# Decoder layer with self-attention, cross-attention and a gated expert feed-forward block

A Trainium2 kernel in raw Bass, and a series of changes to it. Each change is traced through the code, then its result is given.

The kernel walks 16 batch pairs in a software pipeline of 24 steps each, and `SIDE` and `parts` decide which self-attention, projection and normalisation pieces run beside the cross-attention of the current pair. PE writes cross-attention scores into `ps_b`, ACT takes two exponentials of them, and DVE's `probs_lo` subtracts the rounded part, so that each operand is held as a high and a low half. All side pieces share one PSUM bank, `side`: PE waits for every earlier `side_free` release before each piece, and ACT or DVE raises `side_free` when the piece has been read out. Pool splits the context tensors, adds residuals and computes the reciprocal deviations. Semaphore counts alone order the engines; after the pairs, a gate and an expert loop over four row blocks follow.

## The inputs

The reference program's inputs, by name, type and shape:

~~~text
x: float32 [32, 56, 128]
ctx_768: float32 [32, 1500, 96]
L0_attn_Wq: float32 [16, 8, 128]
L0_attn_Wk: float32 [4, 8, 128]
L0_attn_Wv: float32 [4, 8, 128]
L0_attn_Wp: float32 [128, 128]
L0_attn_bp: float32 [128]
L0_xattn_Wq: float32 [128, 512]
L0_xattn_Wk: float32 [96, 512]
L0_xattn_Wv: float32 [96, 512]
L0_xattn_Wo: float32 [512, 128]
L0_xattn_bo: float32 [128]
L0_ffn_gate_w: float32 [128, 8]
L0_ffn_w_gate: float32 [8, 128, 256]
L0_ffn_w_up: float32 [8, 128, 256]
L0_ffn_w_down: float32 [8, 256, 128]
L0_ffn_ws_gate: float32 [128, 256]
L0_ffn_ws_up: float32 [128, 256]
L0_ffn_ws_down: float32 [256, 128]
~~~

## The kernel

This version passes the check below. Parts that the changes do not touch are left out, as marked.

~~~python
from contextlib import ExitStack
import numpy as np
import concourse.bass as bass
from concourse import mybir
ALU = mybir.AluOpType
ACT = mybir.ActivationFunctionType
F32 = mybir.dt.float32
F32R = mybir.dt.float32r
BF16 = mybir.dt.bfloat16
U32 = mybir.dt.uint32
AX = mybir.AxisListType
B, T, C = 32, 56, 128
PT = 2 * T
PAIRS = B // 2
KV, CX = 1500, 96
KT, NT = 125, 12
CHUNK = 4 * KT
XH, XD = 8, 64
XR = XH * T
SH, SG, SJ, SD = 16, 4, 4, 8
EX, ED = 8, 256
FB = 448
NB = B * T // FB
PPB = FB // PT
EPS = 1e-5
S_SCALE = SD ** -0.5
X_SCALE = XD ** -0.5
MASKED = -1e30
MAX_ROW = 24
SIDE = [(0, "S8", "main"), (1, "S3", "second"), (2, "S3", "second"), (3, "S4", "second"),
        (5, "Y0", "post"), (6, "S5", "second"), (7, "Y1", "post"), (8, "S6", "second"),
        (9, "Y2", "post"), (10, "mrow", "main"), (11, "S7", "second"), (12, "S8", "second"),
        (13, "S0q", "first"), (14, "S0k", "first"), (15, "S1", "first"), (16, "S1", "first"),
        (17, "S1", "first"), (18, "S1", "first"), (19, "X2T", "post"), (20, "S2", "first"),
        (21, "S3", "first"), (22, "mrow", "second"), (23, "S3", "first")]
S0K_STEP = 14
S1_GROUP = {15: 0, 16: 1, 17: 2, 18: 3}
S3_GROUP = {21: 0, 23: 1, 1: 2, 2: 3}
Y_HEADS = {5: (0, 1, 2), 7: (3, 4, 5), 9: (6, 7)}
MAXIMA = {1: (0, 1), 2: (2, 3), 3: (4, 5), 4: (6,), 5: (7, 8), 6: (9,), 7: (10, 11),
          13: (0, 1), 14: (2,), 15: (3,), 16: (4,), 17: (5, 6), 18: (7,), 19: (8, 9), 20: (10, 11)}
SIDE_FIRST = (0, 8, 10, 12, 14, 20)
LOOP_FROM, LOOP_TO = 2, PAIRS - 2
def parts(i):
    if not isinstance(i, int):
        return {"main", "post", "second", "first"}
    return {name for name, lo, hi in (("main", 0, PAIRS), ("post", 1, PAIRS + 1),
                                      ("second", -1, PAIRS - 1), ("first", -2, PAIRS - 2))
            if lo <= i < hi}
def side_count(i, step):
    here = sum(1 for s, _, part in SIDE if s < step and part in parts(i))
    if not isinstance(i, int):
        return len(SIDE) * i + (side_count(LOOP_FROM, 0) - len(SIDE) * LOOP_FROM + here)
    return here + sum(1 for j in range(-2, i) for _, _, part in SIDE if part in parts(j))
def side_count_before(i, step):
    if isinstance(i, int):
        return side_count(i - 1, step)
    return side_count(i, 0) - sum(1 for s, _, _ in SIDE if s >= step)
SIDE_END = side_count(PAIRS + 1, 0)
SPLIT_STEPS = [(-2, 16), (-2, 23), (-1, 3)]
EXPERTS = (EX,) + tuple(range(EX))
UNITS = 2 * len(EXPERTS)
GATE_STEPS = 21
CONST_COLS = 128 + 3 + 2 * PT + EX
def bass_decoder_layer(nc, x_t, x_n, ctx_n, ctx_t, s_wq_t, s_wkv_t, s_wp_t, s_bias, x_wq_t, x_wk_t, x_wv_t,
                       x_wo, gate_w, w_gate, w_up, w_down, consts, out):
    with ExitStack() as ctx:
        def sb(name, shape, dt=F32):
            return ctx.enter_context(nc.sbuf_tensor(name, shape, dt))
        def ps(name, shape):
            return ctx.enter_context(nc.psum_tensor(name, shape, F32))
        def sem(name):
            return ctx.enter_context(nc.semaphore(name))
# ... lines 74 to 189 left out
        def bits(ap):
            return ap.bitcast(F32)
        def over(ap, shape):
            return ap.broadcast_to(shape)
        def iterate(eng, body, first, loop_from, loop_to, last):
            for i in range(first, loop_from):
                body(i)
            with eng.Fori(loop_from, loop_to) as i:
                body(i)
            for i in range(loop_to, last):
                body(i)
        def exists(n, count=B, first=0):
            return not isinstance(n, int) or first <= n < count
        def wait(eng, s, n):
            if not isinstance(n, int) or n > 0:
                eng.wait_ge(s, n)
        def take_wait(eng):
            if eng is nc.vector:
                nc.vector.memset(spare[:, 0:1], 0.0)
            else:
                taken[0] = taken[0] % 31 + 1
                nc.gpsimd.tensor_tensor(spare[:, taken[0]:taken[0] + 1], eps[:, 0:1], eps[:, 0:1], ALU.add)
        block = ctx.enter_context(nc.Block())
        @block.sync
        def _(sp):
# ... lines 215 to 229 left out
            def body(i):
                if isinstance(i, int) and i == -2:
                    sp.wait_ge(side_free, side_count(-2, S0K_STEP) + 1)
                    sp.dma_start(xt[:, :], x_t[:, PT:2 * PT]).then_inc(xt_ld, 16)
                    for n, src in ((1, w_up), (2, w_down)):
# ... lines 235 to 237 left out
                for s in range(2):
                    n = 2 * i + s
                    if exists(n + 2, first=1):
                        wait(sp, ctlo_set, 3 * (n + 1) + 3)
                        sp.dma_start(ct_raw[0:CX, 2, :], ctx_t[bass.ds((n + 2) * CX, CX), 2 * CHUNK:3 * CHUNK])\
# ... lines 243 to 246 left out
                    for c in range(2):
                        if exists(n + 3, first=1):
                            wait(sp, ctlo_set, 3 * (n + 2) + c + 1)
                            sp.dma_start(ct_raw[0:CX, c, :],
                                         ctx_t[bass.ds((n + 3) * CX, CX), c * CHUNK:(c + 1) * CHUNK])\
                              .then_inc(ct_ld[c], 16)
                        if c == 0 and exists(n + 2, first=1):
                            wait(sp, vlo_set, n + 2)
                            sp.dma_start(v_raw_t, ctx_n[bass.ds((n + 2) * KT, KT), :]
                                         .rearrange("p (t c) -> p t c", t=NT)).then_inc(v_ld, 16)
                    if s == 1 and exists(i + 3, PAIRS):
                        sp.wait_ge(side_free, side_count(i, S0K_STEP) + 1)
                        sp.dma_start(xt[:, :], x_t[:, bass.ds((i + 3) * PT, PT)]).then_inc(xt_ld, 16)
            iterate(sp, body, -2, LOOP_FROM, PAIRS - 3, PAIRS)
            def store(c):
                sp.wait_ge(out_set, PPB * (c + 1))
                sp.dma_start(out[bass.ds(c * FB, FB), :].rearrange("(q p) n -> p q n", p=PT),
                             out_s[:, :, :]).then_inc(out_st, 16)
            iterate(sp, store, 0, 0, NB, NB)
            sp.wait_ge(out_st, 16 * NB)
        @block.tensor
        def _(pe):
            mm = nc.tensor.matmul
            pe.wait_ge(xw_ld, 64)
            for h in range(XH):
                ins = mm(ps_b[0][:, h // 4, (h % 4) * CX:(h % 4 + 1) * CX], wq_f[:, h, :], wk_f[:, h, :],
                         start=True, stop=True)
            ins.then_inc(prod_full, 1)
            for h in range(XH):
                ins = mm(ps_b[1][0:CX, h // 4, (h % 4) * C:(h % 4 + 1) * C], wv_f[:, h, :], wo_f[:, h, :],
                         start=True, stop=True)
            ins.then_inc(prod_full, 1)
            def maxima(n, s, k):
                chunk, rows = k // 4, k % 4
                if k == 0:
                    pe.wait_ge(xq_hi_set, n + 1)
                if rows == 0:
                    pe.wait_ge(cthi_set, 3 * n + chunk + 1)
                wait(pe, a_max, 12 * n + k - 1)
                mm(ps_a[k % 2][0:PT, 0:CHUNK], xq_hi[0:CX, s, rows * PT:(rows + 1) * PT],
                   ct_hi[0:CX, s, chunk * CHUNK:(chunk + 1) * CHUNK], start=True, stop=True).then_inc(a_full, 1)
            def scores(i, s, t):
                n, u = 2 * i + s, t // 2
                if t == 0:
                    pe.wait_ge(side_free, (side_count(i, 10) if s else side_count_before(i, 22)) + 1)
                if t == 0 and isinstance(i, int) and i == 0 and s == 0:
                    pe.wait_ge(qk_set, 1)
                    pe.wait_ge(vo_set, 1)
                if t % 4 == 0:
                    pe.wait_ge(ctlo_set, 3 * n + t // 4 + 1)
                if t % 2 == 0:
                    wait(pe, plo_set, 6 * n + u - 1)
                dst = ps_b[u % 2][0:KT, t % 2, 0:XR]
                keys = slice(t * KT, (t + 1) * KT)
                mm(dst, ct_hi[:, s, keys], xq_hi[:, s, :], start=True, stop=False)
                mm(dst, ct_hi[0:CX, s, keys], xq_lo[:, s, :], start=False, stop=False)
                ins = mm(dst, ct_lo[:, s, keys], xq_hi[0:CX, s, :], start=False, stop=True)
                if t % 2:
                    ins.then_inc(b_full, 1)
            def sums(n, s, u, k):
                t = 2 * u + k
                if k == 0:
                    pe.wait_ge(plo_set, 6 * n + u + 1)
                if t == 0:
                    pe.wait_ge(vlo_set, n + 1)
                    wait(pe, u_set, n)
                mm(ps_u[0:CX + 1, 0:XR], v_hi[:, s, t, :], p_hi[u % 3][0:KT, k, :],
                   start=(t == 0), stop=False, skip_group_check=True)
                mm(ps_u[0:CX + 1, 0:XR], v_hi[:, s, t, :], p_lo[u % 3][0:KT, k, :],
# ... lines 316 to 320 left out
            def side_work(i, step, name):
                wait(pe, side_free, side_count(i, step))
                if name == "S0q":
                    pe.wait_ge(xt_ld, 16 * (i + 3))
                    if isinstance(i, int) and i == -2:
                        pe.wait_ge(pads_set, 6)
                    for j in range(SJ):
                        ins = mm(side[:, j * PT:(j + 1) * PT], wq_pad[:, j, :, :].rearrange("c g r -> c (g r)"),
                                 xt[:, :], start=True, stop=True)
                elif name == "S0k":
                    mm(side[:, 0:PT], wk_pad[:, :, :].rearrange("c g r -> c (g r)"), xt[:, :], start=True, stop=True)
                    ins = mm(side[0:PT, 128:128 + SG * SD], xt[:, :],
                             swkv[:, 1, :, :].rearrange("c g d -> c (g d)"), start=True, stop=True)
                elif name == "S1":
                    g = S1_GROUP[step]
                    if isinstance(i, int) and i == -2 and g == 0:
# ... lines 337 to 339 left out
                    for j in range(SJ):
                        ins = mm(side[0:PT, j * PT:(j + 1) * PT], q_s[32 * g:32 * g + 32, j * PT:(j + 1) * PT],
                                 k_s[32 * g:32 * g + 32, :], start=False, stop=(j == SJ - 1), skip_group_check=True)
                elif name == "S2":
                    for j in range(SJ):
                        ins = mm(side[:, j * PT:(j + 1) * PT], m_pl[0:PT, j, :], ident[0:PT, 0:PT],
                                 start=True, stop=True)
                elif name == "S3":
                    g = S3_GROUP[step]
                    mm(side[0:PT, 0:SJ * PT], ident_b[0:PT, :], mask_b[:, 1, :, :].rearrange("p j n -> p (j n)"),
                       start=True, stop=False, skip_group_check=True)
                    ins = mm(side[0:PT, 0:SJ * PT], k_s[32 * g:32 * g + 32, :], q_m[32 * g:32 * g + 32, :],
                             start=False, stop=True, skip_group_check=True)
                elif name == "S4":
                    for h in range(SH):
                        g, j = h // SJ, h % SJ
                        ins = mm(side[0:PT, h * (SD + 1):(h + 1) * (SD + 1)], p_s[0:PT, g, j * PT:(j + 1) * PT],
                                 v_s[:, g, :], start=True, stop=True)
                elif name == "S5":
                    ins = nc.tensor.transpose(side[:, 0:PT], o_s[:, :], ident[0:PT, 0:PT])
                elif name == "S6":
                    if isinstance(i, int) and i == -1:
                        pe.wait_ge(swp_ld, 16)
                    ins = mm(side[0:PT, 0:C], o_t[:, :], swp[:, :], start=True, stop=True)
                elif name == "S7":
                    pe.wait_ge(x1_set, i + 2)
                    ins = nc.tensor.transpose(side[:, 0:PT], x1[:, :], ident[0:PT, 0:PT])
                elif name == "S8":
                    s = 0 if step else 1
                    if isinstance(i, int) and i == -1:
                        pe.wait_ge(qk_set, 1)
# ... lines 371 to 405 left out
            iterate(pe, body, -2, LOOP_FROM, LOOP_TO, PAIRS + 1)
            pe.wait_ge(side_free, SIDE_END)
            pe.wait_ge(gw_lo_set, 1)
            for c in range(NB):
# ... lines 410 to 423 left out
            def weights_t():
                pe.wait_ge(gate_step, GATE_STEPS)
                for c in range(NB):
                    wait(pe, wt_set, c)
                    for q in range(PPB):
                        ins = nc.tensor.transpose(w_bank[0:2 * EX, q * PT:(q + 1) * PT], w_hl[:, c * PPB + q, :],
                                                  ident[0:PT, 0:PT])
                    ins.then_inc(wt_full, 1)
                pe.wait_ge(wt_set, NB)
# ... lines 433 to 472 left out
            def experts(c):
                for q in range(UNITS if exists(c, NB) else 8):
                    expert(c, q)
            iterate(pe, experts, 0, 2, NB, NB + 1)
        @block.scalar
        def _(act):
            act_f = nc.scalar.activation
            def copy(dst, src):
                return act_f(dst, src, ACT.Copy)
# ... lines 482 to 485 left out
            def split_weights(n):
                act.wait_ge(w_ld, 16 * (n + 1))
                copy(wsp[n][0][:, :], x_all[:, :]).then_inc(w_hi_set, 1)
            def exp_first(n, u):
                act.wait_ge(b_full, 6 * n + u + 1)
                wait(act, pv_done, 6 * n + u - 2)
                act_f(p_hi[u % 3][0:KT, :, :], ps_b[u % 2][0:KT, :, 0:XR], ACT.Exp, scale=X_SCALE).then_inc(exp_hi, 1)
            def exp_second(n, u):
                act.wait_ge(exp_hi, 6 * n + u + 1)
                b = ps_b[u % 2][0:KT, :, 0:XR]
                act_f(b, b, ACT.Exp, scale=X_SCALE).then_inc(exp_raw, 1)
            def side_work(i, step, name):
                if name in ("S4", "S6", "S1", "S2") or name[0] == "Y":
                    return
                act.wait_ge(side_full, side_count(i, step) + 1)
                if name == "S0q":
                    copy(q_hi[:, :], side[:, 0:SJ * PT]).then_inc(q_hi_set, 1)
                elif name == "S0k":
                    act_f(k_hi[:, :], side[:, 0:PT], ACT.Identity, bias=k_ones).then_inc(k_hi_set, 1)
                elif name == "S3":
                    act_f(p_s[0:PT, S3_GROUP[step], :], side[0:PT, 0:SJ * PT], ACT.Exp, scale=S_SCALE)\
                        .then_inc(side_free, 1)
                elif name == "S5":
                    copy(o_t[:, :], side[:, 0:PT]).then_inc(side_free, 1)
                elif name == "S7":
                    copy(x1t[:, :], side[:, 0:PT]).then_inc(side_free, 1)
                elif name == "S8":
                    copy(xq_hi[0:CX, 1 - step // 12, :], side[0:CX, 0:XR]).then_inc(xq_hi_set, 1)
                elif name == "mrow":
                    copy(xq_hi[CX:CX + 1, 1 - step // 12, :], side[CX:CX + 1, 0:XR]).then_inc(side_free, 1)
                elif name == "X2T":
                    copy(x2t[0][:, bass.ds((i - 1) * PT, PT)], side[:, 0:PT]).then_inc(x2t_hi_set, 1)
            def split_ct(n, s, c):
                act.wait_ge(ct_ld[c], 16 * (n + 1))
                wait(act, b_full, 6 * (n - 2) + 2 * c + 2)
                copy(ct_hi[0:CX, s, c * CHUNK:(c + 1) * CHUNK], ct_raw[0:CX, c, :]).then_inc(cthi_set, 1)
            def split_v(n, s, part):
                tiles = slice(part * 4, part * 4 + 4)
                if part == 0:
                    act.wait_ge(v_ld, 16 * (n + 1))
                    wait(act, pv_done, 6 * (n - 1))
                copy(v_hi[:, s, tiles, 0:CX], v_raw_t[:, tiles, :]).then_inc(vhi_set, 1)
            def save_sums(n, s):
                act.wait_ge(pv_done, 6 * (n + 1))
                copy(u_s[0:CX + 1, :, s * T:(s + 1) * T],
                     ps_u[0:CX + 1, 0:XR].rearrange("p (h t) -> p h t", h=XH)).then_inc(u_set, 1)
            def body(i):
                here = parts(i)
                for step in range(24):
# ... lines 535 to 539 left out
                    if t % 2 == 0:
                        if step == 0 and "post" in here:
                            exp_second(2 * i - 1, 5)
                        elif step and "main" in here:
                            exp_second(2 * i + (step - 1) // 12, (t // 2 - 1) % 6)
                    if step == 4 and "post" in here:
                        save_sums(2 * i - 1, 1)
                    if step == 16 and "main" in here:
                        save_sums(2 * i, 0)
                    for at, name, part in SIDE:
                        if at == step and part in here:
                            side_work(i, step, name)
                    n = 2 * i + s
# ... lines 553 to 566 left out
            def expert(c, q):
                e, half = EXPERTS[q // 2], q % 2
                n = UNITS * c + q
                if exists(c, NB):
# ... lines 571 to 577 left out
                    if e < EX and half == 0:
                        act.wait_ge(wb_full, EX * c + e + 1)
                        wait(act, weighted, 2 * (EX * c + e - 1))
                        copy(wgt_b[:, e % 2, :], ps_b[1][:, 0, 0:FB]).then_inc(wb_set, 1)
                if exists(c, NB) if q else exists(c, NB + 1, 1):
                    r = (q - 1) % UNITS
                    act.wait_ge(hid_set, n)
# ... lines 585 to 590 left out
            def experts(c):
                for q in range(UNITS if exists(c, NB) else 8):
                    expert(c, q)
            iterate(act, experts, 0, 2, NB, NB + 1)
        @block.vector
        def _(dve):
            tt, ts, stt, cp = nc.vector.tensor_tensor, nc.vector.tensor_scalar, nc.vector.scalar_tensor_tensor, \
                nc.vector.tensor_copy
            dve.wait_ge(cst_ld, 16)
            cp(ident_b[:, :], ident[:, 0:PT]).then_inc(masks_set, 1)
            for m in range(2):
                cp(mask_b[:, m, :, :], over(cst[0:PT, None, 131 + m * PT:131 + (m + 1) * PT], [PT, SJ, PT]))\
                    .then_inc(masks_set, 1)
            row_fill = nc.vector.memset
            row_fill(vo_prod[CX:CX + 1, :, 0:C], 0.0).then_inc(rows_set, 1)
            row_fill(vo_prod[CX:CX + 1, :, C:C + 1], 1.0).then_inc(rows_set, 1)
            row_fill(bits(ct_hi[CX:CX + 1, :, :]), 1.0).then_inc(rows_set, 1)
            dve.wait_ge(sw_ld, 32)
            dve.wait_ge(zeroed, 8)
            for r in range(3):
                cp(wq_pad[:, :, :, r * SD:(r + 1) * SD],
                   swq[:, :, :, :].rearrange("c g j d -> c j g d")).then_inc(pads_set, 1)
                cp(wk_pad[:, :, r * SD:(r + 1) * SD], swkv[:, 0, :, :]).then_inc(pads_set, 1)
            dve.wait_ge(prod_full, 2)
            cp(vo_prod[0:CX, :, 0:C], ps_b[1][0:CX, :, :].rearrange("p a (h c) -> p (a h) c", h=4)).then_inc(vo_set, 1)
            dve.wait_ge(gw_hi_set, 1)
            tt(gw_hl[1][:, :], gw[:, :], bits(gw_hl[0][:, :]), ALU.subtract).then_inc(gw_lo_set, 1)
            def split_weights(n):
                dve.wait_ge(w_hi_set, n + 1)
                tt(wsp[n][1][:, :], x_all[:, :], bits(wsp[n][0][:, :]), ALU.subtract).then_inc(w_split, 1)
            def lo_parts(i, step):
                if step == 0 and "post" in parts(i):
                    probs_lo(2 * i - 1, 5)
                elif step and "main" in parts(i):
                    probs_lo(2 * i + (step - 1) // 12, (step % 12 // 2 - 1) % 6)
            def maxima(n, k):
                dve.wait_ge(a_full, 12 * n + k + 1)
                nc.vector.tensor_reduce(mx[:, k % 4, k // 4:k // 4 + 1], ps_a[k % 2][0:PT, 0:CHUNK], AX.X,
                                        ALU.max).then_inc(a_max, 1)
                if k == 11:
                    dve.wait_ge(a_max, 12 * (n + 1))
                    nc.vector.tensor_reduce(negm[:, :], mx[:, :, :], AX.X, ALU.max, negate=True).then_inc(negm_set, 1)
            def probs_lo(n, u):
                dve.wait_ge(exp_raw, 6 * n + u + 1)
                tt(p_lo[u % 3][0:KT, :, :], ps_b[u % 2][0:KT, :, 0:XR], bits(p_hi[u % 3][0:KT, :, :]),
                   ALU.subtract).then_inc(plo_set, 1)
            def statistics(src, st, mv, n, st_set, mv_set):
                nc.vector.bn_stats(st[:, :], src[:, :]).then_inc(st_set, 1)
                dve.wait_ge(st_set, n)
                take_wait(nc.vector)
                nc.vector.bn_aggr(mv[:, :], st[:, :]).then_inc(mv_set, 1)
            def side_work(i, step, name):
                use = side_count(i, step)
                if name in ("S3", "S5", "S7", "mrow"):
                    return
                if name not in ("S0q", "S0k", "S8", "X2T"):
                    dve.wait_ge(side_full, use + 1)
                if name == "S0q":
                    dve.wait_ge(q_hi_set, i + 3)
                    stt(q_s[:, :], bits(q_hi[:, :]), q_part, side[:, 0:SJ * PT], ALU.mult, ALU.add)\
                        .then_inc(side_free, 1)
                elif name == "S0k":
                    dve.wait_ge(k_hi_set, i + 3)
                    stt(k_s[:, :], bits(k_hi[:, :]), k_part, side[:, 0:PT], ALU.mult, ALU.add)
                    cp(v_s[:, :, 0:SD], side[0:PT, 128:128 + SG * SD].rearrange("p (g d) -> p g d", g=SG))\
                        .then_inc(side_free, 1)
                elif name == "S1":
                    at = 32 * S1_GROUP[step] + MAX_ROW
                    nc.vector.tensor_reduce(m_pl[0:PT, :, at:at + 1],
                                            side[0:PT, 0:SJ * PT].rearrange("p (j n) -> p j n", j=SJ), AX.X, ALU.max,
                                            negate=True).then_inc(side_free, 1)
                elif name == "S2":
                    tt(q_m[:, :], side[:, 0:SJ * PT], bits(q_s[:, :]), ALU.add).then_inc(side_free, 1)
                elif name == "S4":
                    o = side[0:PT, 0:SH * (SD + 1)].rearrange("p (h d) -> p h d", h=SH)
                    nc.vector.reciprocal(rl_s[:, :], side[0:PT, SD:SH * (SD + 1):SD + 1]).then_inc(rl_set, 1)
                    dve.wait_ge(rl_set, i + 2)
                    tt(o_s[:, :].rearrange("p (h d) -> p h d", h=SH), o[:, :, 0:SD],
                       over(rl_s[:, :, None], [PT, SH, SD]), ALU.mult).then_inc(side_free, 1)
                elif name == "S6":
                    dve.wait_ge(xr_set, i + 2)
                    tt(r1[:, :], side[0:PT, 0:C], xr[:, :], ALU.add).then_inc(side_free, 1)
                elif name == "S8":
                    buffer = 1 - step // 12
                    dve.wait_ge(xq_hi_set, 2 * i + step // 12 + 2)
                    tt(xq_lo[:, buffer, :], side[0:CX, 0:XR], bits(xq_hi[0:CX, buffer, :]), ALU.subtract)\
                        .then_inc(side_free, 1)
                elif name[0] == "Y":
                    heads = Y_HEADS[step]
                    first, count = heads[0], len(heads)
                    if step == 5:
                        wait(dve, y_summed, 4 * (i - 1))
                    nc.vector.reciprocal(ry[:, 0:count], side[0:PT, C:count * (C + 1):C + 1]).then_inc(ry_set, 1)
                    dve.wait_ge(ry_set, 3 * (i - 1) + list(Y_HEADS).index(step) + 1)
                    tt(y_h[:, first:first + count, :],
                       side[0:PT, 0:count * (C + 1)].rearrange("p (h c) -> p h c", h=count)[:, :, 0:C],
                       over(ry[:, 0:count, None], [PT, count, C]), ALU.mult).then_inc(side_free, 1)
                elif name == "X2T":
                    dve.wait_ge(x2t_hi_set, i)
                    cols = bass.ds((i - 1) * PT, PT)
                    tt(x2t[1][:, cols], side[:, 0:PT], bits(x2t[0][:, cols]), ALU.subtract).then_inc(side_free, 1)
            def body(i):
                here = parts(i)
                for step in range(24):
                    s, t = step // 12, step % 12
                    if isinstance(i, int) and (i, step) in SPLIT_STEPS:
                        split_weights(SPLIT_STEPS.index((i, step)))
                    if t % 2 == 0 and step not in SIDE_FIRST:
                        lo_parts(i, step)
                    for at, name, part in SIDE:
                        if at == step and part in here:
                            side_work(i, step, name)
                    if step == 9 and "second" in here:
                        dve.wait_ge(side_free, side_count(i, 8) + 1)
                        statistics(r1, st1, mv1, i + 2, st1_set, mv1_set)
                    if step == 10 and "second" in here:
                        dve.wait_ge(rstd1_set, i + 2)
                        wait(dve, xb_set, i + 1)
                        ts(x1[:, :], r1[:, :], mv1[:, 0:1], rstd1[:, 1:2], ALU.subtract, ALU.mult).then_inc(x1_set, 1)
                    if step in SIDE_FIRST:
                        lo_parts(i, step)
                    if step == 15 and "post" in here:
                        dve.wait_ge(y_summed, 4 * i)
                        statistics(acc, st2, mv2, i, st2_set, mv2_set)
                    if step == 16 and "post" in here:
                        dve.wait_ge(rstd2_set, i)
                        wait(dve, x2_kept, i - 1)
                        ts(x2[:, :], acc[:, :], mv2[:, 0:1], rstd2[:, 1:2], ALU.subtract, ALU.mult).then_inc(x2_set, 1)
                    if ("second" if s else "main") in here:
                        for k in MAXIMA.get(step, ()):
                            maxima(2 * i + s + 1, k)
            iterate(dve, body, -2, LOOP_FROM, LOOP_TO, PAIRS + 1)
            steps = [0]
            def step(ins):
                steps[0] += 1
                ins.then_inc(gate_step, 1)
                dve.wait_ge(gate_step, steps[0])
            tt(sel, over(ident[0:2 * EX, 0:EX, None], [2 * EX, EX, 128]),
               over(ident[0:2 * EX, EX:2 * EX, None], [2 * EX, EX, 128]), ALU.add).then_inc(sel_set, 1)
            dve.wait_ge(side_full, SIDE_END + 1)
            logits = side[0:PT, 0:PAIRS * EX].rearrange("p (q e) -> p q e", q=PAIRS)
            full = [PT, PAIRS, EX]
            step(nc.vector.tensor_reduce(g1[:, 0, :], logits, AX.X, ALU.max, negate=True))
            step(tt(gt[:, 0, :, :], logits, over(g1[:, 0, :, None], full), ALU.add))
            dve.wait_ge(gate_exp, 1)
# ... lines 736 to 758 left out
            def expert(c, q):
                e = EXPERTS[q // 2]
                n = UNITS * c + q
                if exists(c, NB):
                    if e < EX:
                        dve.wait_ge(weighted, 2 * EX * c + q - 1)
                    else:
                        dve.wait_ge(silu_set, n + 1)
                    dve.wait_ge(up_full, n + 1)
                    wait(dve, hid_lo_set, n - 1)
                    tt(hid[:, q % 2, :], silu_s[:, q % 2, :], ps_b[0][:, q % 2, 0:FB], ALU.mult).then_inc(hid_set, 1)
                if exists(c, NB) if q else exists(c, NB + 1, 1):
                    r = (q - 1) % UNITS
                    dve.wait_ge(hid_hi_set, n)
# ... lines 773 to 793 left out
            def experts(c):
                for q in range(UNITS if exists(c, NB) else 8):
                    expert(c, q)
            iterate(dve, experts, 0, 2, NB, NB + 1)
        @block.gpsimd
        def _(pool):
            ptt, pcp, fill = nc.gpsimd.tensor_tensor, nc.gpsimd.tensor_copy, nc.gpsimd.memset
            for ap, value in ((wq_pad[:, :, :, :], 0.0), (wk_pad[:, :, :], 0.0), (m_pl[:, :, :], 0.0),
                              (v_s[:, :, :], 1.0), (eps[:, :], EPS), (nhalf[:, :], -0.5),
                              (vo_prod[0:CX, :, C:C + 1], 0.0), (bits(v_hi[:, :, :, CX:CX + 1]), 1.0)):
                fill(ap, value).then_inc(zeroed, 1)
            pool.wait_ge(zeroed, 8)
            def split_ct(n, s, c):
                cols = slice(c * CHUNK, (c + 1) * CHUNK)
                pool.wait_ge(cthi_set, 3 * n + c + 1)
                ptt(ct_lo[:, s, cols], ct_raw[0:CX, c, :], bits(ct_hi[0:CX, s, cols]), ALU.subtract)\
                    .then_inc(ctlo_set, 1)
            def split_v(n, s, part):
                tiles = slice(part * 4, part * 4 + 4)
                pool.wait_ge(vhi_set, 3 * n + part + 1)
                ins = ptt(v_lo[:, s, tiles, :], v_raw_t[:, tiles, :], bits(v_hi[:, s, tiles, 0:CX]), ALU.subtract)
                if part == 2:
                    ins.then_inc(vlo_set, 1)
            def rstd(out2, var, n, ve_set, done):
                width = out2[0].shape[-1]
                ptt(out2[0], var, eps[0:PT, 0:width], ALU.add).then_inc(ve_set, 1)
                pool.wait_ge(ve_set, n)
                ptt(out2[1], out2[0], nhalf[0:PT, 0:width], ALU.pow).then_inc(done, 1)
            def body(i):
                here = parts(i)
                for step in range(0 if isinstance(i, int) and i == -2 else 24):
                    s, t = step // 12, step % 12
                    n = 2 * i + s
                    if t == 0 and exists(n + 1):
                        split_ct(n + 1, 1 - s, 2)
                    if t in (4, 8) and exists(n + 2):
                        split_ct(n + 2, s, t // 4 - 1)
                    if t in (5, 7, 10) and exists(n + 1):
                        split_v(n + 1, 1 - s, (5, 7, 10).index(t))
                    if step == 3 and "second" in here:
                        if isinstance(i, int) and i == -1:
                            pool.wait_ge(bias_ld, 16)
                        pool.wait_ge(xn_ld, 16 * (i + 2))
                        wait(pool, mv1_set, i + 1)
                        ptt(xr[:, :], xn[:, :], bias2[:, 0, :], ALU.add).then_inc(xr_set, 1)
                    if step == 9 and "second" in here:
                        pool.wait_ge(mv1_set, i + 2)
                        rstd((rstd1[:, 0:1], rstd1[:, 1:2]), mv1[:, 1:2], i + 2, ve1_set, rstd1_set)
                    if step == 11 and "second" in here:
                        if isinstance(i, int) and i == -1:
                            pool.wait_ge(w_split, 3)
                        pool.wait_ge(x1_set, i + 2)
                        ptt(x_rows[:, bass.ds((i + 1) * C, C)], x1[:, :], bias2[:, 1, :], ALU.add).then_inc(xb_set, 1)
                    if step == 12 and "post" in here:
                        pool.wait_ge(side_free, side_count(i, 9) + 1)
                        for k, half in enumerate((4, 2, 1)):
                            ptt(y_h[:, 0:half, :], y_h[:, 0:half, :], y_h[:, half:2 * half, :], ALU.add)\
                                .then_inc(y_summed, 1)
                            pool.wait_ge(y_summed, 4 * (i - 1) + k + 1)
                        wait(pool, x2_set, i - 1)
                        ptt(acc[:, :], y_h[:, 0, :], x_rows[:, bass.ds((i - 1) * C, C)], ALU.add)\
                            .then_inc(y_summed, 1)
                    if step == 15 and "post" in here:
                        pool.wait_ge(mv2_set, i)
                        rstd((rstd2[:, 0:1], rstd2[:, 1:2]), mv2[:, 1:2], i, ve2_set, rstd2_set)
                    if step == 16 and "post" in here:
                        pool.wait_ge(x2_set, i)
                        take_wait(nc.gpsimd)
                        pcp(x_rows[:, bass.ds((i - 1) * C, C)], x2[:, :]).then_inc(x2_kept, 1)
            iterate(pool, body, -2, LOOP_FROM, LOOP_TO, PAIRS + 1)
            def expert(c, q):
                e, half = EXPERTS[q // 2], q % 2
                if exists(c, NB) and e < EX:
                    pool.wait_ge(silu_set, UNITS * c + q + 1)
                    pool.wait_ge(wb_set, EX * c + e + 1)
                    ptt(silu_s[:, q % 2, :], silu_s[:, q % 2, :], wgt_b[:, e % 2, :], ALU.mult).then_inc(weighted, 1)
                if q == 6 and exists(c, NB + 1, 1):
                    pool.wait_ge(mv3_set, c)
                    rstd((rstd3[:, 0, :], rstd3[:, 1, :]), mv3[:, :, 1], c, ve3_set, rstd3_set)
            def experts(c):
                for q in range(UNITS if exists(c, NB) else 8):
                    expert(c, q)
            iterate(pool, experts, 0, 2, NB, NB + 1)
def constants():
    cst = np.zeros((128, CONST_COLS), np.float32)
# ... lines 879 to 890 left out
def kernel(**inputs):
# ... lines 892 to 917 left out
    for name, value in arrays.items():
        value = np.ascontiguousarray(value)
        feeds["in_" + name] = value
        args.append(nc.dram_tensor("in_" + name, value.shape, mybir.dt.from_np(value.dtype), kind="ExternalInput").ap())
    out = nc.dram_tensor("out", (B * T, C), F32, kind="ExternalOutput").ap()
# ... lines 923 to 926 left out
~~~

## The check

Each version is built for the chip and then run in the instruction-level simulator with its race detector on. The run must end, and the outputs must be finite and agree with the reference within bounds. A version can fail by a data race (a PSUM bank conflict among them), a semaphore race, a deadlock, NaN or inf, wrong values, a read of memory that it has not written, or a refusal by the build. The simulator fills memory that was never written with NaN and refuses most reads of bytes that still belong to an earlier tile.

## Change 1, to the kernel above

~~~diff
--- before.py
+++ after.py
@@ -29,17 +29,16 @@
 MAX_ROW = 24
 SIDE = [(0, "S8", "main"), (1, "S3", "second"), (2, "S3", "second"), (3, "S4", "second"),
         (5, "Y0", "post"), (6, "S5", "second"), (7, "Y1", "post"), (8, "S6", "second"),
-        (9, "Y2", "post"), (10, "mrow", "main"), (11, "S7", "second"), (12, "S8", "second"),
+        (9, "mrow", "main"), (10, "Y2", "post"), (11, "S7", "second"), (12, "S8", "second"),
         (13, "S0q", "first"), (14, "S0k", "first"), (15, "S1", "first"), (16, "S1", "first"),
         (17, "S1", "first"), (18, "S1", "first"), (19, "X2T", "post"), (20, "S2", "first"),
-        (21, "S3", "first"), (22, "mrow", "second"), (23, "S3", "first")]
+        (21, "mrow", "second"), (22, "S3", "first"), (23, "S3", "first")]
 S0K_STEP = 14
 S1_GROUP = {15: 0, 16: 1, 17: 2, 18: 3}
-S3_GROUP = {21: 0, 23: 1, 1: 2, 2: 3}
-Y_HEADS = {5: (0, 1, 2), 7: (3, 4, 5), 9: (6, 7)}
+S3_GROUP = {22: 0, 23: 1, 1: 2, 2: 3}
+Y_HEADS = {5: (0, 1, 2), 7: (3, 4, 5), 10: (6, 7)}
 MAXIMA = {1: (0, 1), 2: (2, 3), 3: (4, 5), 4: (6,), 5: (7, 8), 6: (9,), 7: (10, 11),
           13: (0, 1), 14: (2,), 15: (3,), 16: (4,), 17: (5, 6), 18: (7,), 19: (8, 9), 20: (10, 11)}
-SIDE_FIRST = (0, 8, 10, 12, 14, 20)
 LOOP_FROM, LOOP_TO = 2, PAIRS - 2
 def parts(i):
     if not isinstance(i, int):
@@ -288,7 +287,7 @@
             def scores(i, s, t):
                 n, u = 2 * i + s, t // 2
                 if t == 0:
-                    pe.wait_ge(side_free, (side_count(i, 10) if s else side_count_before(i, 22)) + 1)
+                    pe.wait_ge(side_free, (side_count(i, 9) if s else side_count_before(i, 21)) + 1)
                 if t == 0 and isinstance(i, int) and i == 0 and s == 0:
                     pe.wait_ge(qk_set, 1)
                     pe.wait_ge(vo_set, 1)
@@ -695,8 +694,11 @@
                     s, t = step // 12, step % 12
                     if isinstance(i, int) and (i, step) in SPLIT_STEPS:
                         split_weights(SPLIT_STEPS.index((i, step)))
-                    if t % 2 == 0 and step not in SIDE_FIRST:
-                        lo_parts(i, step)
+                    if t % 2 == 0:
+                        if step == 0 and "post" in here:
+                            probs_lo(2 * i - 1, 5)
+                        elif step and "main" in here:
+                            probs_lo(2 * i + (step - 1) // 12, (t // 2 - 1) % 6)
                     for at, name, part in SIDE:
                         if at == step and part in here:
                             side_work(i, step, name)
@@ -707,8 +709,6 @@
                         dve.wait_ge(rstd1_set, i + 2)
                         wait(dve, xb_set, i + 1)
                         ts(x1[:, :], r1[:, :], mv1[:, 0:1], rstd1[:, 1:2], ALU.subtract, ALU.mult).then_inc(x1_set, 1)
-                    if step in SIDE_FIRST:
-                        lo_parts(i, step)
                     if step == 15 and "post" in here:
                         dve.wait_ge(y_summed, 4 * i)
                         statistics(acc, st2, mv2, i, st2_set, mv2_set)
@@ -845,7 +845,7 @@
                         pool.wait_ge(x1_set, i + 2)
                         ptt(x_rows[:, bass.ds((i + 1) * C, C)], x1[:, :], bias2[:, 1, :], ALU.add).then_inc(xb_set, 1)
                     if step == 12 and "post" in here:
-                        pool.wait_ge(side_free, side_count(i, 9) + 1)
+                        pool.wait_ge(side_free, side_count(i, 10) + 1)
                         for k, half in enumerate((4, 2, 1)):
                             ptt(y_h[:, 0:half, :], y_h[:, 0:half, :], y_h[:, half:2 * half, :], ALU.add)\
                                 .then_inc(y_summed, 1)
~~~

The change swaps each `mrow` with a neighbouring `SIDE` entry, renumbers the tables and waits that name those steps, and always runs `probs_lo` before `side_work`. Two things are to be checked: whether each `side_free` count in `scores` and Pool's `y_h` sum names the entry whose data is read, and whether DVE's earlier `exp_raw` waits form no cycle with PE and ACT.

With the new table, eight entries of a full iteration lie below step 9, and the ninth is `mrow`; `side_count(i, 9) + 1` is its release. The last three are `mrow` at 21 and two `S3`, so in the loop `side_count_before(i, 21) + 1` is `side_count(i, 0)` − 3 + 1, again `mrow`. At `i = 15` only `S8`, `Y0` and `Y1` lie below step 9, and the next entry is `mrow`. Pool's `side_count(i, 10) + 1` names `Y2`, which writes heads 6 and 7 of `y_h`. Since PE waits for all earlier releases before each entry, a count implies its predecessors.

ACT's `body` puts `exp_second` before `side_work`. At steps 0, 12 and 14 DVE's `S8` and `S0k` wait for `xq_hi_set` and `k_hi_set`, raised behind that `exp_second`. At steps 8, 10 and 20 the releases of `S6`, `Y2` and `S2`, and `x1_set` at 10, unlock side entries from 9, 11 and 21 on, DVE's own `statistics`, and Pool's steps 11 and 12, which come after trip `i - 1` has issued every split for `2 * i`, while unit u's tiles, 2u and 2u + 1, need `plo_set` of unit u − 2, raised at an earlier step. No circle closes.

Verdict: it passes the check.

Result: the version passed the check.

## Change 2, on top of change 1

~~~diff
--- before.py
+++ after.py
@@ -617,11 +617,6 @@
             def split_weights(n):
                 dve.wait_ge(w_hi_set, n + 1)
                 tt(wsp[n][1][:, :], x_all[:, :], bits(wsp[n][0][:, :]), ALU.subtract).then_inc(w_split, 1)
-            def lo_parts(i, step):
-                if step == 0 and "post" in parts(i):
-                    probs_lo(2 * i - 1, 5)
-                elif step and "main" in parts(i):
-                    probs_lo(2 * i + (step - 1) // 12, (step % 12 // 2 - 1) % 6)
             def maxima(n, k):
                 dve.wait_ge(a_full, 12 * n + k + 1)
                 nc.vector.tensor_reduce(mx[:, k % 4, k // 4:k // 4 + 1], ps_a[k % 2][0:PT, 0:CHUNK], AX.X,
@@ -703,7 +698,6 @@
                         if at == step and part in here:
                             side_work(i, step, name)
                     if step == 9 and "second" in here:
-                        dve.wait_ge(side_free, side_count(i, 8) + 1)
                         statistics(r1, st1, mv1, i + 2, st1_set, mv1_set)
                     if step == 10 and "second" in here:
                         dve.wait_ge(rstd1_set, i + 2)
~~~

The change deletes the helper `lo_parts` and the `side_free` wait that DVE makes at step 9 before `statistics` on `r1`. Two things are to be checked: whether no call of `lo_parts` is left in the DVE program, and whether `bn_stats` reads `r1` only after the S6 `tensor_tensor` that writes it has completed, in the step order now in force.

`lo_parts` is local to the DVE program. In the version it starts from, `body` calls `probs_lo` inline under `if t % 2 == 0:`, and the later `if step in SIDE_FIRST:` call is already gone. Deleting the helper leaves no dangling call, so this place holds.

`S6` is the step 8 entry, and its `tt(r1[:, :], side[0:PT, 0:C], xr[:, :], ALU.add).then_inc(side_free, 1)` writes `r1`. In the order now in force `probs_lo` comes before `side_work` at step 8, `MAXIMA` has no key 8, and the only entry at step 9 is `mrow`, for which DVE's `side_work` returns without a wait. The next DVE instruction is therefore `bn_stats(st[:, :], src[:, :])` with `src` being `r1`, and nothing between the two waits for the increment that the add carries. The Trainium skill's VectorE page states that the drain between two Vector instructions does not make a same-engine read after write safe, and names a semaphore as one remedy. From `i = -1`, the first trip with `second`, `bn_stats` reads `r1` while the add's write is not ordered before it.

Verdict: it fails with a data race.

Result: the version failed with a data race.

~~~text
RaceCondition: Single-core race (core 0)
READ(r1) without proper synchronization with prior op WRITE(r1) which is DVE instruction #28, but this READ is only synchronized with DVE instructions through #27.
Prior Instruction I-4357 : DVE TensorTensor wait:S[xr_set]>=1 out=[dt.float32@r1_set:[[128, 112], [1, 128]]] in=[dt.float32@side_set:[[512, 112], [1, 128]], dt.float32@xr_set:[[128, 112], [1, 128]]] op=AluOpType.add  update:S[side_free]++1
Current Instruction I-4358 : DVE BNStats out=[dt.float32@st1_set:[[6, 112], [1, 6]]] in=[dt.float32@r1_set:[[128, 112], [1, 128]]]  update:S[st1_set]++1
~~~

## Change 3, to the kernel above

~~~diff
--- before.py
+++ after.py
@@ -695,8 +695,11 @@
                     s, t = step // 12, step % 12
                     if isinstance(i, int) and (i, step) in SPLIT_STEPS:
                         split_weights(SPLIT_STEPS.index((i, step)))
-                    if t % 2 == 0 and step not in SIDE_FIRST:
-                        lo_parts(i, step)
+                    if t % 2 == 0:
+                        if step == 0 and "post" in here:
+                            probs_lo(2 * i - 1, 5)
+                        elif step and "main" in here:
+                            probs_lo(2 * i + (step - 1) // 12, (t // 2 - 1) % 6)
                     for at, name, part in SIDE:
                         if at == step and part in here:
                             side_work(i, step, name)
~~~

The change replaces the guarded `lo_parts` call before DVE's `side_work` with inline `probs_lo` calls at every even step, and keeps the later `lo_parts` call at `SIDE_FIRST` steps. Two things are to be checked: whether `plo_set` rises exactly once per `(n, u)`, as PE's waits count it, and whether every `probs_lo` finds its own scores still in `ps_b[u % 2]`.

At `i = 0` `post` is absent, so step 0 runs no `probs_lo`, and steps 2, 4 and 6 serve units 0, 1 and 2 once each. At step 8 the inline branch runs `probs_lo(0, 3)`, then `side_work` runs `S6`, and then `if step in SIDE_FIRST:` reaches `lo_parts(i, step)`, which runs `probs_lo(0, 3)` again. Both subtracts write `p_lo[3 % 3]`. The second waits only for `exp_raw` at 4, already met, and `S6` between them waits for `side_full` and `xr_set`, which the first subtract does not raise. No wait on `plo_set` stands between them on DVE, so the two writes of `p_lo[0]` are unordered. `plo_set` also reaches 5 with four units made.

The second subtract reads `ps_b[3 % 2]`. The first increment brought `plo_set` to 4, exactly what `scores` of unit 5 asks by `6 * n + u - 1`, so PE is free to refill that buffer. This second fault comes later, since unit 4's tiles precede unit 5's; the repeated write collides already with its own predecessor at step 8.

Verdict: it fails with a data race.

Result: the version failed with a data race.

~~~text
RaceCondition: Single-core race (core 0)
WRITE(p_lo0) without proper synchronization with prior op WRITE(p_lo0) which is DVE instruction #74, but this WRITE is only synchronized with DVE instructions through #72.
Prior Instruction I-4447 : DVE TensorTensor wait:S[exp_raw]>=4 out=[dt.float32r@p_lo0_set:[[896, 125], [1, 896]]] in=[dt.float32@ps_b1_set:[[1024, 125], [512, 2], [1, 448]], dt.float32@p_hi0_set:[[896, 125], [1, 896]]] op=AluOpType.subtract  update:S[plo_set]++1
Current Instruction I-4452 : DVE TensorTensor wait:S[exp_raw]>=4 out=[dt.float32r@p_lo0_set:[[896, 125], [1, 896]]] in=[dt.float32@ps_b1_set:[[1024, 125], [512, 2], [1, 448]], dt.float32@p_hi0_set:[[896, 125], [1, 896]]] op=AluOpType.subtract  update:S[plo_set]++1
~~~
